# A change to a kernel

A Trainium2 kernel in raw Bass. Each change is traced through the code before it is run; then its result is given, and at the end why.

## The inputs

From the reference program:

~~~python
kernel_name = 'mk_conv_preact_d2_conv_nchw256_0f5889'
~~~

The reference program's inputs, by name, type and shape:

~~~text
x: float32 [2, 256, 96, 96]
L0_conv_w_off: float32 [27, 256, 3, 3]
L0_conv_b_off: float32 [27]
L0_conv_w_dcn: float32 [256, 256, 3, 3]
L0_conv_b_dcn: float32 [256]
L0_conv_gamma: float32 [256]
L0_conv_beta: float32 [256]
L1_conv_w_off: float32 [27, 256, 3, 3]
L1_conv_b_off: float32 [27]
L1_conv_w_dcn: float32 [256, 256, 3, 3]
L1_conv_b_dcn: float32 [256]
L1_conv_gamma: float32 [256]
L1_conv_beta: float32 [256]
L1_conv_bn_mean: float32 [256]
L1_conv_bn_var: float32 [256]
~~~

## The kernel

This version passes the check below. Parts that the changes do not touch are left out, as marked.

~~~python
import concourse.bass as bass
from concourse import mybir
from contextlib import ExitStack
F32 = mybir.dt.float32
F16 = mybir.dt.float16
I32 = mybir.dt.int32
U32 = mybir.dt.uint32
ALU = mybir.AluOpType
ACT = mybir.ActivationFunctionType
AX = mybir.AxisListType.X
P = 128
TAPS = 9
OFFS = 27
OPAD = 32
RB = 4
TILE = 128
MACRO = 4
MPX = TILE * MACRO
CORNERS = 4
PAIR = 2
SLOTS = 3
GN_EPS = 1e-5
BN_EPS = 1e-5
WRANGE = 64.0
GROUP = 8
class Shapes:
    def __init__(self, x):
        self.B, self.C, self.H, self.W = x.shape
        self.KC = self.C // P
        self.HW = self.H * self.W
        self.NB = self.H // RB
        self.BPX = RB * self.W
        self.BT = self.BPX // TILE
        self.NT = self.B * self.HW // TILE
        self.NM = self.NT // MACRO
        self.TH, self.TW = self.H + 1, self.W + 1
        self.CH = 1536 if self.HW % 3072 == 0 else 512
        self.NCH = self.HW // self.CH
        assert self.NB % 2 == 0 and self.NM % 2 == 0 and self.NCH % 2 == 0
        assert self.H == self.W and self.HW % MPX == 0 and self.BPX % TILE == 0 and self.W + 2 <= P
class Link:
    def __init__(self, eng, sem):
        self.eng, self.sem, self.at = eng, sem, 0
    def __call__(self, instruction):
        self.at += 1
        instruction.then_inc(self.sem, 1)
        self.eng.wait_ge(self.sem, self.at)
class Tools:
    def __init__(self, nc, sh, keep):
        self.nc, self.sh, self.keep = nc, sh, keep
    def sem(self, name):
        return self.keep.enter_context(self.nc.semaphore(name))
    def sb(self, name, shape, dt, stack=None):
        return (stack or self.keep).enter_context(self.nc.sbuf_tensor(name, shape, dt))
    def ps(self, name, shape, dt, stack):
        return stack.enter_context(self.nc.psum_tensor(name, shape, dt))
def open_count(t, K, eng, sem):
    i, K.opened = K.opened, K.opened + 1
    eng.dma_start(K.opening[0:1, i * P:(i + 1) * P], K.dram["ident"][0:1, :]).then_inc(sem, 16)
def newton_rsqrt(dve, link, v, root, out, tmp):
    link(dve.reciprocal(out, root))
    link(dve.tensor_tensor(tmp, out, out, ALU.mult))
    link(dve.tensor_tensor(tmp, tmp, v, ALU.mult))
    link(dve.tensor_scalar(tmp, tmp, -0.5, 1.5, ALU.mult, ALU.add))
    link(dve.tensor_tensor(out, out, tmp, ALU.mult))
def phase_constants(t, K, dram):
    nc, sh = t.nc, t.sh
    loaded, zero_ready, zeroed = t.sem("const_loaded"), t.sem("zero_ready"), t.sem("border_zeroed")
    rows = sh.TH
    with ExitStack() as st:
        zeros = t.sb("zeros", [P, 2 * sh.C], F32, st)
        block = st.enter_context(nc.Block())
        @block.vector
        def _(dve):
            dve.memset(zeros[:, :], 0.0).then_inc(zero_ready, 1)
        @block.sync
        def _(sp):
            n = 0
            for dst, src in ((K.ident, dram["ident"]), (K.gmat, dram["gmat"]), (K.fold, dram["fold"])):
                sp.dma_start(dst[:, :], src).then_inc(loaded, 16)
                n += 16
            sp.wait_ge(zero_ready, 1)
            z = 0
            for b in range(sh.B):
                tab = dram["table"][b * sh.TH * sh.TW:(b + 1) * sh.TH * sh.TW, :].rearrange(
                    "(y x) (s c) -> y x s c", x=sh.TW, c=sh.C)
                for slot, (dy, dx) in enumerate(((0, 0), (1, 0), (0, 1), (1, 1))):
                    sp.dma_start(tab[dy * sh.H, :, slot, :], zeros[0:sh.TW, 0:sh.C]).then_inc(zeroed, 16)
                    sp.dma_start(tab[1 - dy:1 - dy + sh.H, dx * sh.W, slot, :],
                                 zeros[0:sh.H, 0:sh.C]).then_inc(zeroed, 16)
                    z += 32
            sp.wait_ge(loaded, n)
            sp.wait_ge(zeroed, z)
    assert rows <= P
def phase_input_stats(t, K, x):
    nc, sh = t.nc, t.sh
    loaded = [t.sem(f"in_loaded{i}") for i in range(2)]
    used = t.sem("in_used")
    src = x.rearrange("b (k p) h w -> (b k) p (h w)", p=P)
    with ExitStack() as st:
        xin = [t.sb(f"stat_in{i}", [P, sh.CH], F32, st) for i in range(2)]
        block = st.enter_context(nc.Block())
        @block.sync
        def _(sp):
            with sp.Fori(0, sh.B * sh.KC) as bk:
                for c in range(sh.NCH):
                    sp.wait_ge(used, bk * sh.NCH + (c + 1))
                    sp.dma_start(xin[c % 2][:, :], src[bk, :, c * sh.CH:(c + 1) * sh.CH])\
                        .then_inc(loaded[c % 2], 16)
        @block.vector
        def _(dve):
            dve.sem_inc(used, 2)
            with dve.Fori(0, sh.B * sh.KC) as bk:
                for c in range(sh.NCH):
                    dve.wait_ge(loaded[c % 2], bk * (8 * sh.NCH) + 16 * (c // 2 + 1))
                    for j in range(sh.CH // 512):
                        i = dve.bn_stats(K.xstats[:, bk, c * (sh.CH // 512) + j, :],
                                         xin[c % 2][:, j * 512:(j + 1) * 512])
                    i.then_inc(used, 1)
def phase_group_norm(t, K, tag):
    nc, sh = t.nc, t.sh
# ... lines 122 to 126 left out
    with ExitStack() as st:
# ... lines 128 to 138 left out
        def _(dve):
            link = Link(dve, dve_step)
            for i in range(n):
                link(dve.bn_aggr(mv[:, i, :], K.xstats[:, i, :, :].rearrange("p a b -> p (a b)")))
            dve.tensor_copy(mean[:, :], mv[:, :, 0]).then_inc(mean_ready, 1)
            dve.wait_ge(mean_summed, 1)
            link(dve.tensor_copy(gmean[:, :], ps_mean[:, 0:n]))
            link(dve.tensor_tensor(dev[:, :], mean[:, :], gmean[:, :], ALU.subtract))
            link(dve.tensor_tensor(dev[:, :], dev[:, :], dev[:, :], ALU.mult))
            dve.tensor_tensor(dev[:, :], dev[:, :], mv[:, :, 1], ALU.add).then_inc(var_ready, 1)
            dve.wait_ge(var_summed, 1)
            dve.tensor_scalar(var[:, :], ps_var[:, 0:n], GN_EPS, None, ALU.add).then_inc(root_asked, 1)
            dve.wait_ge(root_done, 1)
            newton_rsqrt(dve, link, var[:, :], root[:, :], K.gscale[:, :], tmp[:, :])
            link(dve.tensor_tensor(tmp[:, :], gmean[:, :], K.gscale[:, :], ALU.mult))
            dve.tensor_scalar(K.gshift[:, :], tmp[:, :], -1.0, None, ALU.mult)
        @block.tensor
        def _(pe):
            pe.wait_ge(mean_ready, 1)
            pe.matmul(ps_mean[:, 0:n], K.gmat[:, :], mean[:, :], start=True, stop=True).then_inc(mean_summed, 1)
            pe.wait_ge(var_ready, 1)
            pe.matmul(ps_var[:, 0:n], K.gmat[:, :], dev[:, :], start=True, stop=True).then_inc(var_summed, 1)
        @block.scalar
        def _(act):
            act.wait_ge(root_asked, 1)
            act.activation(root[:, :], var[:, :], ACT.Sqrt).then_inc(root_done, 1)
def phase_weights(t, K, w, tag):
    nc, sh = t.nc, t.sh
# ... lines 167 to 170 left out
    with ExitStack() as st:
# ... lines 172 to 179 left out
        def _(sp):
            sp.dma_start(wd[:, :].rearrange("p (k n) -> p k n", k=sh.KC),
                         w["w_dcn"].rearrange("(k p) t o -> p k (t o)", p=P)).then_inc(wd_loaded, 16)
            sp.dma_start(wo[:, :].rearrange("p (k n) -> p k n", k=sh.KC),
                         w["w_off"].rearrange("(k p) t o -> p k (t o)", p=P)).then_inc(wo_loaded, 16)
            for j in range(sh.BT):
                sp.dma_start(K.boff[:, j, :], w["b_off"].rearrange("(a n) -> a n", a=1)
                             .to_broadcast([P, OFFS])).then_inc(small_loaded, 16)
            for i, name in enumerate(K.vec_names):
                sp.dma_start(K.vecs[:, i, :], w[name]).then_inc(small_loaded, 16)
            sp.wait_ge(small_loaded, 16 * (sh.BT + len(K.vec_names)))
        @block.vector
        def _(dve):
            link = Link(dve, dve_step)
            link(dve.memset(K.woh[:, :, :], 0.0))
            link(dve.memset(K.wol[:, :, :], 0.0))
            dve.wait_ge(wo_loaded, 16)
            dve.tensor_reduce(amax[:, 1:2], wo[:, :], AX, ALU.max, apply_absolute_value=True).then_inc(max_ready, 1)
            dve.wait_ge(wd_loaded, 16)
            dve.tensor_reduce(amax[:, 0:1], wd[:, :], AX, ALU.max, apply_absolute_value=True).then_inc(max_ready, 1)
            dve.wait_ge(max_done, 1)
            link(dve.tensor_scalar(K.unscale[:, :], gmax[:, :], 1e-30, 1.0 / WRANGE, ALU.max, ALU.mult))
            link(dve.reciprocal(inv[:, :], K.unscale[:, :]))
            link(dve.tensor_scalar(K.woh[:, :, 0:OFFS], wo3, inv[:, 1:2], None, ALU.mult))
            dve.scalar_tensor_tensor(K.wol[:, :, 0:OFFS], wo3, inv[:, 1:2], K.woh[:, :, 0:OFFS],
                                     ALU.mult, ALU.subtract)
            link(dve.tensor_scalar(K.wdh[:, :], wd[:, :], inv[:, 0:1], None, ALU.mult))
            dve.scalar_tensor_tensor(K.wdl[:, :], wd[:, :], inv[:, 0:1], K.wdh[:, :], ALU.mult, ALU.subtract)
        @block.gpsimd
        def _(pool):
            pool.wait_ge(max_ready, 2)
            pool.partition_all_reduce(gmax[:, :], amax[:, :], P, bass.bass_isa.ReduceOp.max).then_inc(max_done, 1)
def phase_prepare(t, K, x, table, tag):
    nc, sh = t.nc, t.sh
    NB, W, KC = sh.NB, sh.W, sh.KC
    HR = RB + 2
    PT = 2 * sh.BT
    CHAIN = 12
    raw_loaded = [t.sem(f"raw_loaded{i}{tag}") for i in range(2)]
    normed = t.sem(f"normed{tag}")
    high_done = t.sem(f"high_done{tag}")
    low_done = t.sem(f"low_done{tag}")
    halo_done = t.sem(f"halo_done{tag}")
    turned = t.sem(f"turned{tag}")
    staged = t.sem(f"staged{tag}")
    written = [t.sem(f"tab_written{i}{tag}") for i in range(2)]
    conv_done = t.sem(f"off_conv{tag}")
    om_copied = t.sem(f"om_copied{tag}")
    om_turned = t.sem(f"om_turned{tag}")
    om_done = t.sem(f"om_done{tag}")
    mask_exp = t.sem(f"mask_exp{tag}")
    coords = t.sem(f"coords{tag}")
    base_loaded = t.sem(f"base_loaded{tag}")
    pads = t.sem(f"pads{tag}")
    xsrc = x.rearrange("b (k p) h w -> b p k (h w)", p=P)
    tab = table.rearrange("(b y x) (s c) -> b y x s c", y=sh.TH, x=sh.TW, c=sh.C)
    with ExitStack() as st:
        raw = [t.sb(f"raw{i}{tag}", [P, KC, HR, W], F32, st) for i in range(2)]
        xn = [t.sb(f"xn{i}{tag}", [P, KC, HR, W], F32, st) for i in range(2)]
        xh = [t.sb(f"xh{i}{tag}", [P, KC, HR, W + 2], F16, st) for i in range(2)]
        xl = [t.sb(f"xl{i}{tag}", [P, KC, HR, W + 2], F16, st) for i in range(2)]
        stage = [t.sb(f"stage{i}{tag}", [W, RB, sh.C], F32, st) for i in range(2)]
        om_sb = [t.sb(f"om_sb{i}{tag}", [P, sh.BPX], F32, st) for i in range(2)]
        base = t.sb(f"base{tag}", [P, sh.NT, 2 * TAPS], F32, st)
        row_base = t.sb(f"row_base{tag}", [P, sh.NT, TAPS], F32, st)
        om = t.sb(f"om{tag}", [P, PT, OFFS], F32, st)
        mask = t.sb(f"mask{tag}", [P, PT, TAPS], F32, st)
        pos = t.sb(f"pos{tag}", [P, PT, 2 * TAPS], F32, st)
        whole = t.sb(f"whole{tag}", [P, PT, 2 * TAPS], I32, st)
        up = t.sb(f"up{tag}", [P, PT, 2 * TAPS], F32, st)
        low = t.sb(f"low{tag}", [P, PT, 2 * TAPS], F32, st)
# ... lines 251 to 253 left out
        below_m = t.sb(f"below_m{tag}", [P, PT, TAPS], F32, st)
        row = t.sb(f"row{tag}", [P, PT, TAPS], F32, st)
        ps_x = [t.ps(f"ps_x{i}{tag}", [P, RB * sh.C], F32, st) for i in range(2)]
        ps_om = [t.ps(f"ps_om{i}{tag}", [P, 512], F32, st) for i in range(2)]
        ps_ot = [t.ps(f"ps_ot{i}{tag}", [P, 512], F32, st) for i in range(2)]
        block = st.enter_context(nc.Block())
        def blocks(eng, body):
            with eng.Fori(0, sh.B) as b:
                body(b * NB, b, 0, 0, 1, HR, "top", None)
                body(b * NB + 1, b, 1, 1, 2, HR, "second", None)
                body(b * NB + 2, b, 2, 0, 2, HR, "third", None)
                with eng.Fori(0, NB // 2 - 2) as q:
                    body(b * NB + q * 2 + 3, b, q * 2 + 3, 1, 2, HR, "odd", b * (NB // 2) + q)
                    body(b * NB + q * 2 + 4, b, q * 2 + 4, 0, 2, HR, "even", b * (NB // 2) + q)
                body(b * NB + (NB - 1), b, NB - 1, 1, 2, HR - 1, "bottom", b * (NB // 2) + (NB // 2 - 2))
        @block.gpsimd
        def _(pool):
            def load(n, b, r, par, lo, hi, place, pair):
                pool.wait_ge(normed, n + 1)
                pool.dma_start(raw[par][:, :, lo:hi, :].rearrange("p k r w -> p k (r w)"),
                               xsrc[b, :, :, bass.ds(r * (RB * W) + (lo - 1) * W, (hi - lo) * W)])\
                    .then_inc(raw_loaded[par], 16)
            blocks(pool, load)
        @block.scalar
        def _(act):
            act.sem_inc(normed, 2)
            act.sem_inc(om_copied, 2)
            def copy_offsets(n, par):
                act.wait_ge(conv_done, n + 3)
                act.wait_ge(om_turned, n + 1)
                act.activation(om_sb[par][:, :], ps_om[par][:, 0:sh.BPX], ACT.Copy).then_inc(om_copied, 1)
            def exp_mask(n, pair):
                act.wait_ge(om_done, n + 3)
                act.wait_ge(coords, (pair + 1) * CHAIN)
                act.activation(mask[:, :, :], om[:, :, 2 * TAPS:3 * TAPS], ACT.Exp, scale=-1.0)\
                    .then_inc(mask_exp, 1)
            def norm(n, b, r, par, lo, hi, place, pair):
                act.wait_ge(raw_loaded[par], n * 8 + (16 - 8 * par))
                act.wait_ge(turned, n + 2)
                act.wait_ge(low_done, n + 1)
                act.nop(nofuse=True)
                for k in range(KC):
                    i = act.activation(xn[par][:, k, lo:hi, :], raw[par][:, k, lo:hi, :], ACT.Identity,
                                       bias=K.gshift[:, bass.ds(b * KC + k, 1)],
                                       scale=K.gscale[:, bass.ds(b * KC + k, 1)])
                i.then_inc(normed, 1)
                act.wait_ge(normed, n + 3)
                act.wait_ge(conv_done, n + 1)
                act.wait_ge(halo_done, n + 2)
                for k in range(KC):
                    i = act.activation(xh[par][:, k, lo:hi, 1:W + 1], xn[par][:, k, lo:hi, :], ACT.Copy)
                i.then_inc(high_done, 1)
                if place == "even":
                    exp_mask(n - 3, pair)
                if place == "bottom":
                    exp_mask(n - 2, pair)
                if place != "top":
                    copy_offsets(n - 1, 1 - par)
                if place == "bottom":
                    copy_offsets(n, par)
                    exp_mask(n, pair + 1)
            blocks(act, norm)
        @block.vector
        def _(dve):
# ... lines 318 to 327 left out
            dve.wait_ge(pads, 1)
            dve.memset(K.idx[:, sh.NT:sh.NT + MACRO, :], 0)
            dve.wait_ge(base_loaded, 32)
            def store_offsets(n, par):
                dve.wait_ge(om_turned, n + 3)
                dve.scalar_tensor_tensor(
                    om[:, par * sh.BT:(par + 1) * sh.BT, :],
                    ps_ot[par][:, 0:sh.BT * OPAD].rearrange("p (t o) -> p t o", o=OPAD)[:, :, 0:OFFS],
                    K.unscale[:, 1:2], K.boff[:, :, :], ALU.mult, ALU.add).then_inc(om_done, 1)
            ys, xs = slice(0, 2 * TAPS, 2), slice(1, 2 * TAPS, 2)
            def chain(pair, first):
                done = [first]
                def link(instruction):
                    done[0] += 1
                    instruction.then_inc(coords, 1)
                    dve.wait_ge(coords, pair * CHAIN + (CHAIN + done[0]))
                return link
            def cells(n, pair):
                link, tiles = chain(pair, 0), bass.ds(pair * PT, PT)
                dve.wait_ge(om_done, n + 3)
                link(dve.tensor_tensor(pos[:, :, :], om[:, :, 0:2 * TAPS], base[:, tiles, :], ALU.add))
                link(dve.tensor_scalar(pos[:, :, :], pos[:, :, :], -1.0, float(sh.H), ALU.max, ALU.min))
                link(dve.tensor_copy(whole[:, :, :], pos[:, :, :]))
                link(dve.tensor_tensor(up[:, :, :], whole[:, :, :], pos[:, :, :], ALU.is_gt))
                link(dve.tensor_tensor(low[:, :, :], whole[:, :, :], up[:, :, :], ALU.subtract))
                link(dve.tensor_scalar(low[:, :, :], low[:, :, :], float(sh.H - 1), None, ALU.min))
            def rows_and_weights(pair):
                link, tiles = chain(pair, CHAIN // 2), bass.ds(pair * PT, PT)
                dve.scalar_tensor_tensor(row[:, :, :], low[:, :, ys], float(sh.TW), low[:, :, xs],
                                         ALU.mult, ALU.add)
                link(dve.tensor_tensor(above[:, :, :], pos[:, :, :], low[:, :, :], ALU.subtract))
                dve.tensor_tensor(K.idx[:, tiles, :], row[:, :, :], row_base[:, tiles, :], ALU.add)
                link(dve.tensor_scalar(below[:, :, :], above[:, :, :], -1.0, 1.0, ALU.mult, ALU.add))
                dve.wait_ge(mask_exp, pair + 1)
                link(dve.tensor_scalar(mask[:, :, :], mask[:, :, :], 1.0, None, ALU.add))
                link(dve.reciprocal(mask[:, :, :], mask[:, :, :]))
                dve.tensor_tensor(below_m[:, :, :], below[:, :, ys], mask[:, :, :], ALU.mult)
                link(dve.tensor_tensor(above_m[:, :, :], above[:, :, ys], mask[:, :, :], ALU.mult))
                for corner, (wy, wx) in enumerate(((below_m, below), (above_m, below), (below_m, above),
                                                   (above_m, above))):
                    i = dve.tensor_tensor(K.wts[:, tiles, :, corner], wy[:, :, :], wx[:, :, xs], ALU.mult)
                link(i)
            def split_and_stage(n, b, r, par, lo, hi, place, pair):
                dve.wait_ge(conv_done, n + 1)
                dve.wait_ge(halo_done, n + 2)
                dve.wait_ge(low_done, n + 2)
                for buf in (xh, xl):
                    if place == "bottom":
                        dve.memset(buf[par][:, :, HR - 1:HR, :], 0.0)
                    if place == "top":
                        i = dve.memset(buf[par][:, :, 0:1, :], 0.0)
                    else:
                        i = dve.tensor_copy(buf[par][:, :, 0:2, :], buf[1 - par][:, :, HR - 2:HR, :])
                i.then_inc(halo_done, 1)
                dve.wait_ge(high_done, n + 1)
                for k in range(KC):
                    i = dve.tensor_tensor(xl[par][:, k, lo:hi, 1:W + 1], xn[par][:, k, lo:hi, :],
                                          xh[par][:, k, lo:hi, 1:W + 1], ALU.subtract)
                i.then_inc(low_done, 1)
                if place == "even":
                    dve.wait_ge(mask_exp, pair + 1)
                if place not in ("top", "second"):
                    store_offsets(n - 2, par)
                dve.wait_ge(turned, n + 3)
                dve.wait_ge(written[par], n * 32 + (16 - 32 * par))
                dve.tensor_copy(stage[par][:, :, :].rearrange("w r c -> w (r c)"), ps_x[par][0:W, :])\
                    .then_inc(staged, 1)
                if place in ("odd", "bottom"):
                    cells(n - 2, pair)
                if place in ("even", "bottom"):
                    rows_and_weights(pair)
                if place == "bottom":
                    store_offsets(n - 1, 1 - par)
                    store_offsets(n, par)
                    cells(n, pair + 1)
                    rows_and_weights(pair + 1)
            blocks(dve, split_and_stage)
        terms = [(k, tap) for k in range(KC) for tap in range(TAPS)]
        @block.tensor
        def _(pe):
            pe.sem_inc(turned, 2)
            pe.sem_inc(conv_done, 2)
            pe.sem_inc(om_turned, 2)
            pe.wait_ge(pads, 1)
            def turn_offsets(n, par):
                pe.wait_ge(om_copied, n + 3)
                pe.wait_ge(om_done, n + 1)
                for j in range(sh.BT):
                    i = pe.matmul(ps_ot[par][:, j * OPAD:(j + 1) * OPAD], om_sb[par][:, j * TILE:(j + 1) * TILE],
                                  K.fold[:, :], start=True, stop=True)
                i.then_inc(om_turned, 1)
            def turn_and_convolve(n, b, r, par, lo, hi, place, pair):
                pe.wait_ge(normed, n + 3)
                pe.wait_ge(staged, n + 1)
                for row_ in range(RB):
                    for k in range(KC):
                        at = row_ * sh.C + k * P
                        src = xn[1 - par][:, k, HR - 1, :] if row_ == 0 and place != "top" else xn[par][:, k, 1 + row_, :]
                        i = pe.transpose(ps_x[par][0:W, at:at + P], src, K.ident[:, :])
                i.then_inc(turned, 1)
                if place not in ("top", "second"):
                    turn_offsets(n - 2, par)
                pe.wait_ge(low_done, n + 3)
                pe.wait_ge(om_copied, n + 1)
                for pas, (wt, xt) in enumerate(((K.woh, xh), (K.wol, xh), (K.woh, xl))):
                    for q, (k, tap) in enumerate(terms):
                        g = q % 4
                        ky, kx = tap // 3, tap % 3
                        i = pe.matmul(ps_om[par][g * OPAD:(g + 1) * OPAD, 0:sh.BPX],
                                      wt[:, k * TAPS + tap, :],
                                      xt[par][:, k, ky:ky + RB, kx:kx + W],
                                      start=(pas == 0 and q < 4), stop=(pas == 2 and q >= len(terms) - 4))
                i.then_inc(conv_done, 1)
                if place == "bottom":
                    turn_offsets(n - 1, 1 - par)
                    turn_offsets(n, par)
            blocks(pe, turn_and_convolve)
        @block.sync
        def _(sp):
            for par in range(2):
                open_count(t, K, sp, written[par])
            for dst, name in ((base, "base"), (row_base, "row_base")):
                sp.dma_start(dst[:, :, :].rearrange("p t k -> p (t k)"), K.dram[name]).then_inc(base_loaded, 16)
            def write(n, b, r, par, lo, hi, place, pair):
                sp.wait_ge(staged, n + 3)
                for slot, (dy, dx) in enumerate(((0, 0), (1, 0), (0, 1), (1, 1))):
                    sp.dma_start(tab[b, bass.ds(r * RB + (1 - dy), RB), 1 - dx:1 - dx + W, slot, :]
                                 .rearrange("r x c -> x r c"), stage[par][:, :, :]).then_inc(written[par], 16)
            blocks(sp, write)
            for par in range(2):
                sp.wait_ge(written[par], 32 * sh.B * NB + 16)
def phase_sample(t, K, table, dst, residual, tag):
    nc, sh = t.nc, t.sh
    KC, C = sh.KC, sh.C
    SPI = 2 * TAPS
    LAG = 2
    gathered = [[t.sem(f"gathered{i}_{j}{tag}") for j in range(MACRO // PAIR)] for i in range(SLOTS)]
    idx_ready = t.sem(f"idx_ready{tag}")
    corner0 = t.sem(f"corner0{tag}")
    mixed = t.sem(f"mixed{tag}")
    sampled = t.sem(f"sampled{tag}")
    turned = t.sem(f"s_turned{tag}")
    high_done = t.sem(f"s_high{tag}")
    low_done = t.sem(f"s_low{tag}")
    convolved = t.sem(f"convolved{tag}")
    evacuated = t.sem(f"evacuated{tag}")
    finished = t.sem(f"finished{tag}")
    stored = [t.sem(f"stored{i}{tag}") for i in range(2)]
    res_loaded = [t.sem(f"res_loaded{i}{tag}") for i in range(2)] if residual is not None else None
    MPI = sh.HW // MPX
    def by_pixel(a):
        return a.rearrange("b (k p) h w -> b p k (h w)", p=P)
    with ExitStack() as st:
        G = [t.sb(f"G{i}{tag}", [P, MACRO, CORNERS * C], F32, st) for i in range(SLOTS)]
# ... lines 482 to 484 left out
        outs = [t.sb(f"outs{i}{tag}", [P, KC, MPX], F32, st) for i in range(2)]
        idxs = [t.sb(f"idxs{i}{tag}", [P, MACRO, TAPS], U32, st) for i in range(2)]
        res = [t.sb(f"res{i}{tag}", [P, KC, MPX], F32, st) for i in range(2)] if residual is not None else None
        ps_t = [t.ps(f"ps_t{i}{tag}", [P, KC, MPX], F32, st) for i in range(2)]
        ps_o = [t.ps(f"ps_o{i}{tag}", [P, KC, MPX], F32, st) for i in range(2)]
        block = st.enter_context(nc.Block())
        @block.gpsimd
        def _(pool):
            with pool.Fori(0, sh.NM // 2) as it:
                for s in range(SPI):
                    n, mp, tap, slot = it * SPI + s, s // TAPS, s % TAPS, s % SLOTS
                    if tap == 0:
                        pool.wait_ge(idx_ready, it * 2 + (mp + 1))
                    for j in range(MACRO):
                        if j % PAIR == 0:
                            pool.wait_ge(sampled, n * MACRO + (j + PAIR))
                            pool.nop(nofuse=True)
                        pool.indirect_dma_start(
                            G[slot][:, j, :], None, table,
                            bass.IndirectOffsetOnAxis(idxs[mp][:, j, tap:tap + 1], 0))\
                            .then_inc(gathered[slot][j // PAIR], 16)
        def turns(eng, body):
            for s in range(LAG):
                body(0, s, False)
            with eng.Fori(0, sh.NM // 2 - 1) as it:
                for s in range(LAG, SPI + LAG):
                    body(it, s, False)
            for s in range(LAG, SPI):
                body(sh.NM // 2 - 1, s, s == SPI - 1)
        def weight(it, s, j, corner):
            tile = it * (2 * MACRO) + (s // TAPS * MACRO + j)
            if isinstance(tile, int):
                return K.wts[:, tile:tile + 1, s % TAPS, corner]
            return K.wts[:, bass.ds(tile, 1), s % TAPS, corner]
        @block.scalar
        def _(act):
            act.sem_inc(evacuated, 2)
            def high(it, s):
                n, par = it * SPI + s, s % 2
                act.wait_ge(turned, n + 3)
                act.wait_ge(convolved, n + 1)
                act.activation(sh_[par][:, :, :], ps_t[par][:, :, :], ACT.Copy).then_inc(high_done, 1)
            def evacuate(it, mp):
                m = it * 2 + mp
                act.wait_ge(convolved, it * SPI + (mp + 1) * TAPS + 2)
                act.wait_ge(finished, m + 1)
                act.wait_ge(stored[mp], it * 16 + 16)
                for k in range(KC):
                    if residual is None:
                        i = act.activation(outs[mp][:, k, :], ps_o[mp][:, k, :], ACT.Identity,
                                           bias=K.oshift[:, k:k + 1], scale=K.oscale[:, k:k + 1])
                    else:
                        i = act.activation(outs[mp][:, k, :], ps_o[mp][:, k, :], ACT.Relu,
                                           bias=K.oshift[:, k:k + 1], scale=K.oscale[:, k:k + 1])
                i.then_inc(evacuated, 1)
            def step(it, s, last):
                n, slot, par = it * SPI + s, s % SLOTS, s % 2
                act.wait_ge(turned, n + 1)
                for j in range(MACRO):
                    if j % PAIR == 0:
                        act.wait_ge(gathered[slot][j // PAIR],
                                    it * (16 * PAIR * SPI // SLOTS) + 16 * PAIR * (s // SLOTS + 1))
                        act.nop(nofuse=True)
                    act.activation(acc[par][:, j, :], G[slot][:, j, 0:C], ACT.Copy,
                                   scale=weight(it, s, j, 0)).then_inc(corner0, 1)
                if s:
                    high(it, s - 1)
                if s in (TAPS + 1, SPI + 1):
                    evacuate(it, s // TAPS - 1)
                if last:
                    high(it, s)
                    evacuate(it, 1)
            turns(act, step)
        @block.vector
        def _(dve):
            dve.sem_inc(sampled, SLOTS * MACRO)
            dve.sem_inc(low_done, 2)
            dve.sem_inc(finished, 2)
            def stage_rows(tile, mp):
                dve.tensor_copy(idxs[mp][:, :, :], K.idx[:, tile, :]).then_inc(idx_ready, 1)
            def low(it, s):
                n, par = it * SPI + s, s % 2
                dve.wait_ge(high_done, n + 1)
                dve.tensor_tensor(sl_[par][:, :, :], ps_t[par][:, :, :], sh_[par][:, :, :], ALU.subtract)\
                    .then_inc(low_done, 1)
            def finish(it, mp):
                m = it * 2 + mp
                dve.wait_ge(evacuated, m + 3)
                if residual is None:
                    for k in range(KC):
                        i = dve.bn_stats(K.ystats[:, k, m, :], outs[mp][:, k, :])
                else:
                    dve.wait_ge(res_loaded[mp], it * 16 + 16)
                    i = dve.tensor_tensor(outs[mp][:, :, :], outs[mp][:, :, :], res[mp][:, :, :], ALU.add)
                i.then_inc(finished, 1)
            stage_rows(slice(0, MACRO), 0)
            def step(it, s, last):
                n, slot, par = it * SPI + s, s % SLOTS, s % 2
                if s % TAPS == 0:
                    dve.wait_ge(sampled, (n + SLOTS) * MACRO)
                    first = it * (2 * MACRO) + (s // TAPS + 1) * MACRO
                    stage_rows(slice(first, first + MACRO) if isinstance(first, int) else bass.ds(first, MACRO),
                               (s // TAPS + 1) % 2)
                for pair in range(MACRO // PAIR):
                    for corner in range(1, CORNERS):
                        for half in range(PAIR):
                            j = pair * PAIR + half
                            if corner == 1:
                                dve.wait_ge(corner0, n * MACRO + j + 1)
                            else:
                                dve.wait_ge(mixed, (n * (MACRO // PAIR) + pair) * (2 * PAIR)
                                            + ((corner - 2) * PAIR + half + 1))
                            dve.scalar_tensor_tensor(
                                acc[par][:, j, :], G[slot][:, j, corner * C:(corner + 1) * C],
                                weight(it, s, j, corner), acc[par][:, j, :], ALU.mult, ALU.add)\
                                .then_inc(sampled if corner == CORNERS - 1 else mixed, 1)
                if s:
                    low(it, s - 1)
                if s in (TAPS + 1, SPI + 1):
                    finish(it, s // TAPS - 1)
                if last:
                    low(it, s)
                    finish(it, 1)
            turns(dve, step)
        @block.tensor
        def _(pe):
            pe.sem_inc(turned, 2)
            pe.sem_inc(convolved, 2)
            def turn(it, s):
                n, par = it * SPI + s, s % 2
                pe.wait_ge(sampled, (n + 1 + SLOTS) * MACRO)
                pe.wait_ge(low_done, n + 1)
                for j in range(MACRO):
                    for k in range(KC):
                        i = pe.transpose(ps_t[par][:, k, j * TILE:(j + 1) * TILE],
                                         acc[par][:, j, k * P:(k + 1) * P], K.ident[:, :])
                i.then_inc(turned, 1)
            def convolve(it, s):
                n, par, mp, tap = it * SPI + s, s % 2, s // TAPS % 2, s % TAPS
                pe.wait_ge(low_done, n + 3)
                if tap == 0:
                    pe.wait_ge(evacuated, it * 2 + (s // TAPS + 1))
                for o in range(KC):
                    for k in range(KC):
                        at = (k * TAPS + tap) * C + o * P
                        for pas, (wt, xt) in enumerate(((K.wdh, sh_), (K.wdh, sl_), (K.wdl, sh_))):
                            i = pe.matmul(ps_o[mp][:, o, :], wt[:, at:at + P], xt[par][:, k, :],
                                          start=(tap == 0 and k == 0 and pas == 0),
                                          stop=(tap == TAPS - 1 and k == KC - 1 and pas == 2))
                i.then_inc(convolved, 1)
            def step(it, s, last):
                turn(it, s)
                if s:
                    convolve(it, s - 1)
                if last:
                    convolve(it, s)
            turns(pe, step)
        @block.sync
        def _(sp):
            for mp in range(2):
                open_count(t, K, sp, stored[mp])
            with sp.Fori(0, sh.B) as b:
                with sp.Fori(0, MPI // 2) as q:
                    for mp in range(2) if residual is not None else ():
                        sp.wait_ge(finished, b * MPI + q * 2 + (mp + 1))
                        sp.dma_start(res[mp][:, :, :],
                                     by_pixel(residual)[b, :, :, bass.ds(q * (2 * MPX) + mp * MPX, MPX)])\
                            .then_inc(res_loaded[mp], 16)
                    for mp in range(2):
                        sp.wait_ge(evacuated if residual is None else finished, b * MPI + q * 2 + (mp + 3))
                        sp.dma_start(by_pixel(dst)[b, :, :, bass.ds(q * (2 * MPX) + mp * MPX, MPX)],
                                     outs[mp][:, :, :]).then_inc(stored[mp], 16)
            for mp in range(2):
                sp.wait_ge(stored[mp], 16 * (sh.NM // 2) + 16)
def phase_out_scale(t, K, running, tag):
    nc, sh = t.nc, t.sh
    v = {name: K.vecs[:, i, :] for i, name in enumerate(K.vec_names)}
    un = K.unscale[:, 0:1]
    dve_step = t.sem(f"os_step{tag}")
    root_asked, root_done = t.sem(f"os_root_asked{tag}"), t.sem(f"os_root_done{tag}")
    with ExitStack() as st:
        tmp = t.sb(f"os_tmp{tag}", [P, sh.KC], F32, st)
        inv = t.sb(f"os_inv{tag}", [P, sh.KC], F32, st)
        var = t.sb(f"os_var{tag}", [P, sh.KC], F32, st)
        root = t.sb(f"os_root{tag}", [P, sh.KC], F32, st)
        block = st.enter_context(nc.Block())
        @block.vector
        def _(dve):
            link = Link(dve, dve_step)
            if not running:
                link(dve.memset(tmp[:, :], 1.0))
                dve.tensor_scalar(K.oscale[:, :], tmp[:, :], un, None, ALU.mult)
                dve.tensor_copy(K.oshift[:, :], v["b_dcn"])
                return
            dve.tensor_scalar(var[:, :], v["bn_var"], BN_EPS, None, ALU.add).then_inc(root_asked, 1)
            dve.wait_ge(root_done, 1)
            newton_rsqrt(dve, link, var[:, :], root[:, :], inv[:, :], tmp[:, :])
            link(dve.tensor_tensor(inv[:, :], inv[:, :], v["gamma"], ALU.mult))
            dve.tensor_scalar(K.oscale[:, :], inv[:, :], un, None, ALU.mult)
            link(dve.tensor_tensor(tmp[:, :], v["b_dcn"], v["bn_mean"], ALU.subtract))
            link(dve.tensor_tensor(tmp[:, :], tmp[:, :], inv[:, :], ALU.mult))
            dve.tensor_tensor(K.oshift[:, :], tmp[:, :], v["beta"], ALU.add)
        @block.scalar
        def _(act):
            if running:
                act.wait_ge(root_asked, 1)
                act.activation(root[:, :], var[:, :], ACT.Sqrt).then_inc(root_done, 1)
def phase_batch_norm(t, K, tag):
    nc, sh = t.nc, t.sh
    v = {name: K.vecs[:, i, :] for i, name in enumerate(K.vec_names)}
    dve_step = t.sem(f"bn_step{tag}")
    root_asked, root_done = t.sem(f"bn_root_asked{tag}"), t.sem(f"bn_root_done{tag}")
    with ExitStack() as st:
# ... lines 698 to 703 left out
        def _(dve):
            link = Link(dve, dve_step)
            for k in range(sh.KC):
                link(dve.bn_aggr(mv[:, k, :], K.ystats[:, k, :, :].rearrange("p a b -> p (a b)")))
            dve.tensor_scalar(var[:, :], mv[:, :, 1], BN_EPS, None, ALU.add).then_inc(root_asked, 1)
            dve.wait_ge(root_done, 1)
            newton_rsqrt(dve, link, var[:, :], root[:, :], K.bscale[:, :], tmp[:, :])
            link(dve.tensor_tensor(K.bscale[:, :], K.bscale[:, :], v["gamma"], ALU.mult))
            link(dve.tensor_tensor(tmp[:, :], mv[:, :, 0], K.bscale[:, :], ALU.mult))
            dve.tensor_tensor(K.bshift[:, :], v["beta"], tmp[:, :], ALU.subtract)
        @block.scalar
        def _(act):
            act.wait_ge(root_asked, 1)
            act.activation(root[:, :], var[:, :], ACT.Sqrt).then_inc(root_done, 1)
def phase_residual(t, K, x, y, dst, tag):
    nc, sh = t.nc, t.sh
    loaded = [t.sem(f"r_loaded{i}{tag}") for i in range(2)]
    relued = t.sem(f"r_relued{tag}")
    done = t.sem(f"r_done{tag}")
    stored = [t.sem(f"r_stored{i}{tag}") for i in range(2)]
    view = {n: a.rearrange("b (k p) h w -> b k p (h w)", p=P) for n, a in (("x", x), ("y", y), ("d", dst))}
    per = sh.KC * sh.NCH
    with ExitStack() as st:
# ... lines 727 to 731 left out
        def _(sp):
            with sp.Fori(0, sh.B) as b:
                for k in range(sh.KC):
                    for c in range(sh.NCH):
                        i, px = c % 2, slice(c * sh.CH, (c + 1) * sh.CH)
                        sp.wait_ge(done, b * per + (k * sh.NCH + c + 1))
                        sp.dma_start(yb[i][:, :], view["y"][b, k, :, px]).then_inc(loaded[i], 16)
                        sp.dma_start(xb[i][:, :], view["x"][b, k, :, px]).then_inc(loaded[i], 16)
        @block.scalar
        def _(act):
            with act.Fori(0, sh.B) as b:
                for k in range(sh.KC):
                    for c in range(sh.NCH):
                        i = c % 2
                        act.wait_ge(loaded[i], b * (per * 16) + (k * sh.NCH + c - i) * 16 + 32)
                        act.activation(yb[i][:, :], yb[i][:, :], ACT.Relu, bias=K.bshift[:, k:k + 1],
                                       scale=K.bscale[:, k:k + 1]).then_inc(relued, 1)
        @block.vector
        def _(dve):
            dve.sem_inc(done, 2)
            with dve.Fori(0, sh.B) as b:
                for k in range(sh.KC):
                    for c in range(sh.NCH):
                        i, n = c % 2, b * per + k * sh.NCH + c
                        dve.wait_ge(relued, n + 1)
                        dve.wait_ge(stored[i], b * (per * 8) + ((k * sh.NCH + c - i) * 8 + 16))
                        dve.tensor_tensor(ob[i][:, :], yb[i][:, :], xb[i][:, :], ALU.add).then_inc(done, 1)
                        dve.wait_ge(done, n + 3)
                        for j in range(sh.CH // 512):
                            q = dve.bn_stats(K.xstats[:, bass.ds(b * sh.KC + k, 1), c * (sh.CH // 512) + j, :],
                                             ob[i][:, j * 512:(j + 1) * 512])
                        q.then_inc(K.counted, 1)
        @block.gpsimd
        def _(pool):
            for i in range(2):
                open_count(t, K, pool, stored[i])
            with pool.Fori(0, sh.B) as b:
                for k in range(sh.KC):
                    for c in range(sh.NCH):
                        i, n, px = c % 2, b * per + k * sh.NCH + c, slice(c * sh.CH, (c + 1) * sh.CH)
                        pool.wait_ge(K.counted, n + 1)
                        pool.dma_start(view["d"][b, k, :, px], ob[i][:, :]).then_inc(stored[i], 16)
            for i in range(2):
                pool.wait_ge(stored[i], 8 * sh.B * per + 16)
class Kept:
    pass
def deformable_net(nc, x, layers, consts, out):
    sh = Shapes(x)
    KC, C = sh.KC, sh.C
    with ExitStack() as keep:
        t = Tools(nc, sh, keep)
        K = Kept()
        K.ident = t.sb("ident", [P, P], F32)
        K.gmat = t.sb("gmat", [P, P], F32)
        K.fold = t.sb("fold", [P, OPAD], F32)
        K.xstats = t.sb("xstats", [P, sh.B * KC, sh.HW // 512, 6], F32)
        K.ystats = t.sb("ystats", [P, KC, sh.NM, 6], F32)
        K.gscale = t.sb("gscale", [P, sh.B * KC], F32)
        K.gshift = t.sb("gshift", [P, sh.B * KC], F32)
        K.oscale = t.sb("oscale", [P, KC], F32)
        K.oshift = t.sb("oshift", [P, KC], F32)
        K.bscale = t.sb("bscale", [P, KC], F32)
        K.bshift = t.sb("bshift", [P, KC], F32)
        K.unscale = t.sb("unscale", [P, 2], F32)
        K.vecs = t.sb("vecs", [P, 5, KC], F32)
        K.boff = t.sb("boff", [P, sh.BT, OFFS], F32)
        K.wdh = t.sb("wdh", [P, KC * TAPS * C], F16)
        K.wdl = t.sb("wdl", [P, KC * TAPS * C], F16)
        K.woh = t.sb("woh", [P, KC * TAPS, OPAD], F16)
        K.wol = t.sb("wol", [P, KC * TAPS, OPAD], F16)
        K.wts = t.sb("wts", [P, sh.NT, TAPS, CORNERS], F32)
        K.idx = t.sb("idx", [P, sh.NT + MACRO, TAPS], U32)
        K.opening, K.opened = t.sb("opening", [1, 10 * P], F32), 0
        K.counted = t.sem("counted")
        table = nc.dram_tensor("table", [sh.B * sh.TH * sh.TW, CORNERS * C], F32).ap()
        y = nc.dram_tensor("conv_out", [sh.B, C, sh.H, sh.W], F32).ap()
        x1 = nc.dram_tensor("layer_out", [sh.B, C, sh.H, sh.W], F32).ap()
        dram = dict(consts, table=table)
        K.dram = dram
        phase_constants(t, K, dram)
        phase_input_stats(t, K, x)
        for layer, w in enumerate(layers):
            tag = f"_{layer}"
            src = x if layer == 0 else x1
            running = "bn_var" in w
            K.vec_names = [n for n in ("b_dcn", "gamma", "beta", "bn_mean", "bn_var") if n in w]
            phase_group_norm(t, K, tag)
            phase_weights(t, K, w, tag)
            phase_out_scale(t, K, running, tag)
            phase_prepare(t, K, src, table, tag)
            if running:
                phase_sample(t, K, table, out, src, tag)
            else:
                phase_sample(t, K, table, y, None, tag)
                phase_batch_norm(t, K, tag)
                phase_residual(t, K, src, y, x1, tag)
def kernel(**inputs):
    import numpy as np
    import concourse.bacc as bacc
    from concourse.bass_utils import run_bass_kernel_spmd
    x = np.ascontiguousarray(inputs["x"])
    B, C, H, W = x.shape
    arrays = {"x": x}
    for layer in range(2):
        pre = f"L{layer}_conv_"
        for name in ("w_off", "b_off", "w_dcn", "b_dcn", "gamma", "beta") + (("bn_mean", "bn_var") if layer else ()):
            a = np.asarray(inputs[pre + name])
            if name.startswith("w_"):
                a = a.reshape(a.shape[0], C, TAPS).transpose(1, 2, 0)
            elif name != "b_off":
                a = a.reshape(C // P, P).T
            arrays[f"l{layer}_{name}"] = np.ascontiguousarray(a)
    NT = B * H * W // TILE
    lane, tile, tap = np.arange(P)[:, None, None], np.arange(NT)[None, :, None], np.arange(TAPS)[None, None, :]
    pixel = (tile * TILE + lane) % (H * W)
    where = np.stack([pixel // W - 1 + tap // 3, pixel % W - 1 + tap % 3], axis=-1)
    arrays["base"] = where.astype(np.float32).reshape(P, NT * TAPS * 2)
    first = tile * TILE // (H * W) * ((H + 1) * (W + 1)) + (W + 1) + 1
    arrays["row_base"] = np.broadcast_to(first, (P, NT, TAPS)).astype(np.float32).reshape(P, NT * TAPS)
    chan = np.arange(P)
    arrays["ident"] = np.eye(P, dtype=np.float32)
    arrays["gmat"] = ((chan[:, None] // GROUP == chan[None, :] // GROUP) / np.float32(GROUP)).astype(np.float32)
    arrays["fold"] = (chan[:, None] % OPAD == np.arange(OPAD)[None, :]).astype(np.float32)
    nc = bacc.Bacc("TRN2", target_bir_lowering=False, num_devices=1)
    aps = {name: nc.dram_tensor(f"in_{name}", a.shape, mybir.dt.from_np(a.dtype), kind="ExternalInput").ap()
           for name, a in arrays.items()}
    out = nc.dram_tensor("out", x.shape, F32, kind="ExternalOutput").ap()
    layers = [{name[3:]: ap for name, ap in aps.items() if name.startswith(f"l{layer}_")} for layer in range(2)]
    consts = {name: aps[name] for name in ("base", "row_base", "ident", "gmat", "fold")}
    deformable_net(nc, aps["x"], layers, consts, out)
    r = run_bass_kernel_spmd(nc, [{f"in_{name}": a for name, a in arrays.items()}], core_ids=[0])
    return r.results[0]["out"]
~~~

## The check

Each version is built for the chip and then run in the instruction-level simulator with its race detector on. The run must end, and the outputs must be finite and agree with the reference within bounds. A version can fail by a data race, a semaphore race, a deadlock, NaN or inf, wrong values, a read of memory that it has not written, or a refusal by the build. The simulator fills memory that was never written with NaN and refuses most reads of bytes that still belong to an earlier tile. The race detector takes semaphore waits and drains, with what follows from them, as order. Queue order serves between TensorE's matmuls and transposes, except in the row-tile case below; on another engine it does not order a compute instruction's write after an earlier compute instruction's read, whatever the distance. It also counts as data races, when nothing orders them, two engines on one PSUM bank and 32-partition quadrant, reads included; two matmuls from different row tiles of one tiling mode into one bank and quadrant; and two Pool instructions in which different Q7 cores both read or both write the same 16 partitions, the cores being counted from each operand's start partition. A wait on an engine's compute instruction covers its earlier compute instructions. Most reads of SBUF or PSUM bytes last written under another tensor's name are refused, padding included.

## Change 1, to the kernel above

~~~diff
--- before.py
+++ after.py
@@ -356,7 +356,8 @@
                 dve.scalar_tensor_tensor(row[:, :, :], low[:, :, ys], float(sh.TW), low[:, :, xs],
                                          ALU.mult, ALU.add)
                 link(dve.tensor_tensor(above[:, :, :], pos[:, :, :], low[:, :, :], ALU.subtract))
-                dve.tensor_tensor(K.idx[:, tiles, :], row[:, :, :], row_base[:, tiles, :], ALU.add)
+                dve.tensor_tensor(row[:, :, :], row[:, :, :], row_base[:, tiles, :], ALU.add)
+                dve.tensor_scalar(K.idx[:, tiles, :], row[:, :, :], 1024.0, None, ALU.mult)
                 link(dve.tensor_scalar(below[:, :, :], above[:, :, :], -1.0, 1.0, ALU.mult, ALU.add))
                 dve.wait_ge(mask_exp, pair + 1)
                 link(dve.tensor_scalar(mask[:, :, :], mask[:, :, :], 1.0, None, ALU.add))
@@ -501,7 +502,7 @@
                             pool.nop(nofuse=True)
                         pool.indirect_dma_start(
                             G[slot][:, j, :], None, table,
-                            bass.IndirectOffsetOnAxis(idxs[mp][:, j, tap:tap + 1], 0))\
+                            bass.IndirectOffsetOnAxis(idxs[mp][:, j, tap:tap + 1], 1))\
                             .then_inc(gathered[slot][j // PAIR], 16)
         def turns(eng, body):
             for s in range(LAG):
~~~

### Trace

1. The diff, hunk by hunk.
 - Hunk 1, `rows_and_weights` on VectorE: the add of `row` and `row_base` now writes back into `row` (F32, [128, PT, 9]). A new `tensor_scalar` multiplies `row` by 1024.0 into `K.idx[:, tiles, :]` (U32). Neither carries an increment.
 - Hunk 2, `phase_sample` on the Pool queue: the gather's `IndirectOffsetOnAxis` changes its axis from 0 to 1. The index slice, `G[slot]`, `table` and the `gathered` increments stay.

2. Does the link count of the chain still agree with `CHAIN = 12`? In `cells` there are six links. In `rows_and_weights` they are `above`, `below`, `mask` + 1, `reciprocal`, `above_m` and the final `i`, six again. The two hunk 1 instructions are unlinked, just as the single old one was. For pair 0, `done` starts at 6, so the link on `above` waits for `coords` >= 0 + 12 + 7 = 19 and the link on `below` for 20. For pair 1 they are 31 and 32. `exp_mask` still waits for `(pair + 1) * CHAIN`. The numbers are unchanged, so no wait hangs because of the edit.

3. Is `row` complete when the in-place add reads it? `scalar_tensor_tensor(row...)` comes first with no increment, then `link(dve.tensor_tensor(above...))` increments `coords` and waits for it. A wait on an engine's compute instruction covers its earlier compute instructions, so at 19 the first write of `row` has landed. Reading and writing the same elements within one instruction at the same access pattern is the form that `pos` and `mask` also take. This read closes with the wait on `above`.

4. Is the sum complete when the multiplication reads it? The lines are adjacent:
 `dve.tensor_tensor(row[:, :, :], row[:, :, :], row_base[:, tiles, :], ALU.add)`
 `dve.tensor_scalar(K.idx[:, tiles, :], row[:, :, :], 1024.0, None, ALU.mult)`
 The first writes all PT * 9 elements of `row` per partition; the second reads those same elements. The first has no `then_inc`, and no `wait_ge` or drain stands between them. The last wait passed is the one for 19, which precedes the add. The next wait is for 20 on `below`, which follows the multiplication. On pair 0 nothing therefore covers the add before its result is read.

5. Could the Vector queue itself give that order? The Trainium skill's page on the Vector engine says that the pipeline flush between Vector instructions is not a data-visibility fence: it reports a dependent read without a semaphore seeing the tail of the previous output stale. Between compute instructions, the check recognises queue order only for TensorE's matmuls and transposes, the row-tile case apart, and on another engine wants waits or drains. Hence write-then-read on `row` is unordered on pair 0, on a middle pair (waits at `pair * 12 + 19` and `+ 20` again surround both), and on the last pair in the `"bottom"` body. The old code had only one read of `row` after a covered write, and its output `K.idx` was not read again in that chain.

6. Is the next write of `row` ordered after the multiplication? The link on `below` follows it, and its wait for 20 covers earlier instructions, so the following pair's `scalar_tensor_tensor(row...)` comes later. The reuse closes there.

7. Are the scaled indices right in value? The scale 1024 equals `CORNERS * C` = 4 * 256 if C is 256, as the kernel name suggests. Axis 1 of `table` has a unit element step, so row * 1024 names the same starting element as row on axis 0. Multiplication by a power of two is exact in fp32, and the result is far below 2^32 for a table of this kind. The tail `K.idx[:, sh.NT:sh.NT + MACRO, :]` stays 0, and 0 has the same start under both axes. Arithmetic gives no fault provided the axis only selects the offset's step.

8. Is the operand form legal? The `tensor_scalar` has an F32 SBUF input, an immediate and a U32 SBUF output, within VectorE's reach. The Trainium skill does not say how an axis of 1 is lowered in an indirect DMA; a builder refusal or a different gather length remains an open possibility and not a finding from these lines.

9. Weighing: the write of `row` followed directly by its read lacks an ordering event on every schedule and every pair, and it occurs in layer 0's `phase_prepare`, before any gather. The axis change looks consistent in value and carries only an undocumented builder risk. The forecast is a data race on `row` between the in-place add and the multiplication into `K.idx`.

Verdict before the run: it fails with a data race (chance of passing: 5 in 100).

### Result

The version failed with a data race.

~~~text
RaceCondition: Single-core race (core 0)
READ(row_0) without proper synchronization with prior op WRITE(row_0) which is DVE instruction #149, but this READ is only synchronized with DVE instructions through #148.
Prior Instruction I-914 : DVE TensorTensor out=[dt.float32@row_0_set:[[54, 128], [1, 54]]] in=[dt.float32@row_0_set:[[54, 128], [1, 54]], dt.float32@row_base_0_set:R[DVE_tmp_919][[1296, 128], [1, 54]]] op=AluOpType.add 
Current Instruction I-923 : DVE TensorScalarPtr out=[dt.uint32@idx_set:R[DVE_tmp_921][[1332, 128], [1, 54]]] in=[dt.float32@row_0_set:[[54, 128], [1, 54]], 1024] op0=AluOpType.mult reverse0=False op1=AluOpType.bypass reverse1=False apply_transpose=False is_tensor_scalar_addr=False is_scalar_tensor_tensor=False is_tensor_tensor_scan=False negate_second_output=False 
  Fi
~~~

## Trying a fix

Step 4 found this: `row_0` is written by the TensorTensor add, DVE instruction #149, and read by the TensorScalarPtr with 1024, synchronised only through #148. A repair needs one wait between them; the existing link on `below` supplies it without changing `CHAIN`.

~~~diff
--- before.py
+++ after.py
@@ -358,6 +358,6 @@
                 link(dve.tensor_tensor(above[:, :, :], pos[:, :, :], low[:, :, :], ALU.subtract))
                 dve.tensor_tensor(row[:, :, :], row[:, :, :], row_base[:, tiles, :], ALU.add)
+                link(dve.tensor_scalar(below[:, :, :], above[:, :, :], -1.0, 1.0, ALU.mult, ALU.add))
                 dve.tensor_scalar(K.idx[:, tiles, :], row[:, :, :], 1024.0, None, ALU.mult)
-                link(dve.tensor_scalar(below[:, :, :], above[:, :, :], -1.0, 1.0, ALU.mult, ALU.add))
                 dve.wait_ge(mask_exp, pair + 1)
                 link(dve.tensor_scalar(mask[:, :, :], mask[:, :, :], 1.0, None, ALU.add))
~~~

The wait for `below` now covers the add before the multiplication reads `row`. The link on `mask` + 1 covers that read before the next pair writes `row`. Six links remain, so all counts stay. Indices stay exact, being whole numbers times a power of two. The remaining risk is axis 1: the build may refuse it or the gather may move another length than 1024 elements, which the race would have hidden. That risk is moderate. Chance of passing: 73 in 100.

The patched version passed the check.

The pass confirms that the wait on `below` orders the add before the multiplication, and that axis 1 with indices scaled by 1024 gives values within bounds; the patched version was not run on a chip. The lines that give `coords` its opening count are left out; that the wait for 20 on pair 0 is met only once `below` is done rests on an opening count of `CHAIN`, and the pass agrees with that. The patch cures the fault, adds no wait and keeps the whole change. It gives up only issuing the multiplication ahead of that wait. On "the build may refuse it": the failing version had already been built with axis 1.

## Why change 1 failed

The check's rule decides: outside TensorE, queue order does not order these accesses, so only a wait or drain counts. Before the change, one add read `row` after the wait on `above` and wrote `K.idx` directly, with no intermediate sum to read back. The Trainium skill's Vector engine page reports stale same-engine reads measured on trn2, so a chip is exposed to wrong gather offsets too; this exact pair was not run there.

The trace in hindsight. The forecast was right. Step 4 decided it for pair 0, and step 5 repeats it for later pairs. Recounted, the link values 19, 20, 31 and 32 and the six links in each half agree with `chain`. Step 8's doubt whether the builder takes axis 1 is settled: the failing version was built with it and ran as far as the race. Step 7's values were first tested by the patched version, which kept the scale of 1024 and axis 1 and passed; that also removes step 8's doubt about the gather length.

To carry over. When one instruction on an engine other than TensorE is split into two through a scratch tile, check that a semaphore wait or a drain covers the first one's write before the second reads it; adjacency on the queue does not.
